# A change to a kernel

A Trainium2 kernel in Tile for eight cores. Each change is traced through the code before it is run; then its result is given, and at the end why.

## The inputs

From the reference program:

~~~python
kernel_name = 'mk_perceiver_d1_seqx_r4_de3200'
~~~

The reference program's inputs, by name, type and shape, before any split over the cores:

~~~text
x: bfloat16 [128, 32, 256]
ctx_1024: bfloat16 [128, 257, 256]
L0_xattn_Wq: bfloat16 [256, 256]
L0_xattn_bq: bfloat16 [256]
L0_xattn_Wk: bfloat16 [256, 256]
L0_xattn_bk: bfloat16 [256]
L0_xattn_Wv: bfloat16 [256, 256]
L0_xattn_bv: bfloat16 [256]
L0_xattn_Wo: bfloat16 [256, 256]
L0_xattn_bo: bfloat16 [256]
L0_attn_q_w: bfloat16 [256, 256]
L0_attn_q_b: bfloat16 [256]
L0_attn_k_w: bfloat16 [256, 256]
L0_attn_k_b: bfloat16 [256]
L0_attn_v_w: bfloat16 [256, 256]
L0_attn_v_b: bfloat16 [256]
L0_attn_o_w: bfloat16 [256, 256]
L0_attn_o_b: bfloat16 [256]
L0_attn_qn_scale: bfloat16 [256]
L0_attn_kn_scale: bfloat16 [256]
L0_ffn_gate_w: bfloat16 [256, 8]
L0_ffn_gate_b: bfloat16 [8]
L0_ffn_w1: bfloat16 [8, 256, 1024]
L0_ffn_b1: bfloat16 [8, 1024]
L0_ffn_w2: bfloat16 [8, 1024, 256]
L0_ffn_b2: bfloat16 [8, 256]
~~~

## The kernel

This version passes the check below. Parts that the changes do not touch are left out, as marked.

~~~python
import ml_dtypes
import numpy as np
import concourse.bass as bass
from concourse import mybir
from concourse.libnrt import PhysicalAddress, get_dma_mask_from_physical, logical_to_physical_core_id
dt = mybir.dt
AF = mybir.ActivationFunctionType
ALU = mybir.AluOpType
AX = mybir.AxisListType
ET = mybir.EngineType
F32, BF, F16 = dt.float32, dt.bfloat16, dt.float16
NCORE = 8
NB = 16
NG = 4
D = 256
H = 16
SL = 64
CAP = 160
SAFE = 140.0
SHIFT = 60.0
STEPS = (1, 4)
HB = 2
def input_shard_spec():
    return {}
class _Pack:
    def __init__(self):
        self.cols, self.at, self.n = [], {}, 0
    def add(self, name, arr):
        a = np.zeros((128, arr.shape[1]), np.float32)
        a[: arr.shape[0]] = arr
        self.at[name] = (self.n, arr.shape[0], arr.shape[1])
        self.cols.append(a)
        self.n += a.shape[1]
    def array(self):
        return np.ascontiguousarray(np.concatenate(self.cols, 1))
# ... lines 36 to 71 left out
def kernel(tc, ins, outs):
# ... lines 73 to 85 left out
    with ExitStack() as st:
        cst = st.enter_context(tc.tile_pool(name="cst", bufs=1))
        wk = st.enter_context(tc.tile_pool(name="wk", bufs=2))
        pp = st.enter_context(tc.tile_pool(name="pp", bufs=1, space=bass.MemoryType.PSUM))
        def ps(dtype=F32, shape=(128, 512), tag="x"):
            return pp.tile(list(shape), dtype, tag=tag, bufs=2, name="ps" + tag)
        def sc_tile():
            return pp.tile([128, 2, 512], F32, tag="sc", bufs=2, name="sc")
        pid = nc.sync.partition_id()
        ct_all = cst.tile([128, K.n], F32, name="ct_all")
        ch_all = cst.tile([128, KH.n], BF, name="ch_all")
        iota = cst.tile([128, 512], F16, name="iota")
        def C(name):
            o, rows, n = K.at[name]
            return ct_all[0:rows, o:o + n]
        identb_t = cst.tile([128, 128], BF, name="identb")
        r4_t = cst.tile([4, K4.n], BF, name="r4")
        def C4(name):
            o, rows, n = K4.at[name]
            return r4_t[0:4, o:o + n]
        def CH(name):
            o, rows, n = KH.at[name]
            return ch_all[0:rows, o:o + n]
        nc.scalar.dma_start(identb_t[:], ibtab[:, :])
        nc.gpsimd.dma_start(ct_all[:], ctab[:, :])
        rmask = cst.tile([4, 8], F32, name="rmask")
# ... lines 112 to 114 left out
        epsb = cst.tile([128, 3], F32, name="epsb")
# ... lines 116 to 119 left out
        onesb = cst.tile([128, 128], BF, name="onesb")
        nc.gpsimd.memset(onesb[:], 1.0)
        def program(exact):
            wnat = {}
            names = ["L0_xattn_Wq", "L0_xattn_Wk", "L0_xattn_Wv", "L0_xattn_Wo", "L0_attn_q_w", "L0_attn_k_w", "L0_attn_v_w", "L0_attn_o_w"]
            def load_w(nm, eng):
                t = cst.tile([128, 2, D], BF, tag="nat", bufs=5, name="nat")
                eng.dma_start(t[:], ins[nm][:, :].rearrange("(t p) c -> p t c", p=128))
                wnat[nm] = t
            xin = cst.tile([128, NG, D], BF, name="xin")
# ... lines 130 to 136 left out
            vrow = cst.tile([16, D], BF, name="vrow")
# ... lines 138 to 142 left out
            ctx = cst.tile([128, NB, 512], BF, name="ctx")
            ctail = cst.tile([16, D], BF, name="ctail")
            def load_ctx(j0, n):
                for j in range(j0, j0 + n):
                    nc.sync.dma_start(ctx[:, j], cv[bass.ds(pid, 1), j // 4, j % 4, 0:256, :].rearrange("o (p t) d -> p (o t d)", t=2))
# ... lines 148 to 154 left out
            bc = cst.tile([128, 3, D], BF, name="bc")
            for i, nm in enumerate(["L0_xattn_bo", "L0_attn_v_b", "L0_attn_o_b"]):
                nc.gpsimd.dma_start(bc[:, i], ins[nm][:].rearrange("(o d) -> o d", o=1).broadcast_to([128, D]))
            gbc = cst.tile([128, 8], BF, name="gbc")
            nc.sync.dma_start(gbc[:], ins["L0_ffn_gate_b"][:].rearrange("(o d) -> o d", o=1).broadcast_to([128, 8]))
            gw_b = cst.tile([128, 2, 8], BF, name="gw_b")
# ... lines 161 to 166 left out
            def load_expert(e, pool, tag):
                bufs = 6 if tag == "P" else 1
                ta, tb_ = {"P": ("P", "P"), "v4": ("v4_0", "v4_1")}.get(tag, (tag + "a", tag + "b"))
                t1 = pool.tile([128, 2, 1024], BF, tag=ta, bufs=bufs, name="w1")
                nc.sync.dma_start(t1[:], ins["L0_ffn_w1"][e].rearrange("(t p) f -> p t f", p=128))
                t2 = pool.tile([128, 8, 256], BF, tag=tb_, bufs=bufs, name="w2")
                nc.sync.dma_start(t2[:], ins["L0_ffn_w2"][e].rearrange("(t p) d -> p t d", p=128))
                we[e] = (t1, t2)
            for e in range(4):
                load_expert(e, cst, "we%d" % e)
            vf = cst.tile([128, 16, 2], F32, name="vf")
            vecT = cst.tile([128, 2, 16], BF, name="vecT")
            p = pp.tile([128, 2, 16], BF, tag="sc", bufs=2, name="pvec")
# ... lines 180 to 183 left out
            p = pp.tile([128, 2, 2], F32, tag="sc", bufs=2, name="pvec")
# ... lines 185 to 187 left out
            gwf = cst.tile([128, 2, 8], F32, name="gwf")
            def wT_ps(nm):
                p = ps(BF, (128, 2, 256))
                for ct in range(2):
                    for ot in range(2):
                        nc.tensor.transpose(p[:, ct, ot * 128:(ot + 1) * 128], wnat[nm][:, ot, ct * 128:(ct + 1) * 128], identb)
                return p
            wT = {}
            def plain_wT(nm):
                t = cst.tile([128, 2, 256], BF, name="T_" + nm)
                nc.vector.tensor_copy(t[:], wT_ps(nm)[:])
                wT[nm] = t
            for nm in names[:3]:
                plain_wT(nm)
            def rsqrt_act(dst, src, bias, scale=1.0):
                nc.scalar.activation(dst, src, AF.Ln, bias=bias, scale=scale)
                nc.scalar.activation(dst, dst, AF.Exp, scale=-0.5)
            def mean_var(src, tag):
                s6 = wk.tile([128, 6], F32, tag="s6" + tag, name="s6")
                mv = wk.tile([128, 2], F32, tag="mv" + tag, name="mv")
                nc.vector.bn_stats(s6[:], src)
                nc.vector.bn_aggr(mv[:], s6[:])
                return mv
            def pair_T(src, tag, pt="s"):
                p = ps(F32, (128, 2, 128), pt)
                for ct in range(2):
                    nc.tensor.transpose(p[:, ct, :], src[:, ct * 128:(ct + 1) * 128], ident)
                hi = wk.tile([128, 2, 128], F16, tag="hi" + tag, name="hi")
                lo = wk.tile([128, 2, 128], F16, tag="lo" + tag, name="lo")
                nc.scalar.copy(hi[:], p[:])
                nc.vector.tensor_sub(lo[:], p[:], hi[:])
                return hi, lo
            def make_q(g):
                mv = mean_var(xin[:, g], "l1")
                rs = wk.tile([128, 1], F32, tag="rs", name="rs")
                rsqrt_act(rs[:], mv[:, 1:2], epsb[:, 0:1])
                xn = wk.tile([128, D], F32, tag="xn", bufs=1, name="xn")
# ... lines 225 to 235 left out
                qfh = wk.tile([128, 2, 128], F16, tag="qfh", name="qfh")
                qfl = wk.tile([128, 2, 128], F16, tag="qfl", name="qfl")
# ... lines 238 to 241 left out
                qh = wk.tile([128, 2, 4, 4, 32], F16, tag="qh", name="qh")
                ql = wk.tile([128, 2, 4, 4, 32], F16, tag="ql", name="ql")
                for par in range(4):
                    m = C("par")[:, par:par + 1]
                    for full, bd in ((qfh, qh), (qfl, ql)):
                        dst, src = bd[:].rearrange("p h b r q -> p (h b) r q")[:, :, par], full[:].rearrange("p h (b q) -> p (h b) q", b=4)
                        if g == 0 and bd is qh:
                            nc.scalar.mul(dst, src, m)
                        else:
                            nc.vector.tensor_scalar(dst, src, m, None, op0=ALU.mult)
                qbd[g] = (qh, ql, qfh, qfl)
                qa = wk.tile([128, 8, 32], F16, tag="qa", bufs=1, name="qa")
                nc.vector.tensor_scalar(qa[:].rearrange("p a q -> p (a q)").bitcast(dt.uint16), qfh[:].rearrange("p h q -> p (h q)").bitcast(dt.uint16), 0x7FFF, None, op0=ALU.bitwise_and)
                qm = wk.tile([128, 8], F32, tag="qm", name="qm")
                nc.vector.tensor_reduce(qm[:], qa[:], axis=AX.X, op=ALU.max)
                qmh = cst.tile([128, 8, 8], F16, name="qmh%d" % g)
# ... lines 258 to 261 left out
            nmax = cst.tile([128, NB], F32, name="nmax")
            scl = cst.tile([128, NB], F32, name="scl")
            def drain(*gens):
                gens = list(gens)
                while gens:
                    for q in list(gens):
                        try:
                            next(q)
                        except StopIteration:
                            gens.remove(q)
# ... lines 272 to 277 left out
            ctT = cst.tile([128, 2, 16], BF, name="ctT")
            nc.vector.tensor_copy(ctT[:], p[:])
            ctR = cst.tile([128, 2, 4, 2, 4, 8], BF, name="ctR")
# ... lines 281 to 288 left out
            ktl = cst.tile([128, 2, 16], F32, name="ktl")
            for hg in range(2):
                nc.vector.tensor_scalar(ktl[:, hg], p[:, hg], vf[:, 1, hg:hg + 1], None, op0=ALU.add)
            kbd32 = cst.tile([128, 2, 16, 8], F32, name="kbd32")
            kbh = cst.tile([128, 2, 16, 8], F16, name="kbh")
            kbl = cst.tile([128, 2, 16, 8], F16, name="kbl")
# ... lines 295 to 300 left out
            def tail(g):
# ... lines 302 to 307 left out
                pm = wk.tile([64, 128], F32, tag="pm", bufs=1, name="pm")
# ... lines 309 to 315 left out
                vb = wk.tile([64, 16, 17], F32, tag="vb", bufs=2, name="vb")
# ... lines 317 to 320 left out
            NVX = 8
            vxs = []
            for i in range(NVX):
                t = cst.tile([128, 2, 16, 17], F32, tag="vx%d" % i, name="vx%d" % i)
                nc.gpsimd.memset(t[:, :, :, 16:17], 1.0)
                vxs.append(t)
            def kv(b2, res):
                cT = wk.tile([128, 2, 2, 256], BF, tag="cT", name="cT")
# ... lines 329 to 336 left out
                kh = wk.tile([128, 2, 2, 256], F16, tag="kh", name="kh")
                kl = wk.tile([128, 2, 2, 256], F16, tag="kl", name="kl")
# ... lines 339 to 345 left out
                def v_proj(b):
                    p = ps(F32, (128, 2, 256))
                    for t in range(2):
                        for kt in range(2):
                            nc.tensor.matmul(p[:, t, :], lhsT=cT[:, kt, b, t * 128:(t + 1) * 128], rhs=wT["L0_xattn_Wv"][:, kt, :], start=kt == 0, stop=kt == 1)
                    vx = vxs[(2 * b2 + b) % NVX]
                    src = p[:].rearrange("p t (h d) -> p (t h) d", h=16)
                    dst = vx[:].rearrange("p t h e -> p (t h) e")[:, :, 0:16]
                    nc.scalar.copy(dst, src)
                v_proj(0)
                yield
                ka = wk.tile([128, 2, 2, 256], F16, tag="ka", bufs=1, name="ka")
# ... lines 358 to 370 left out
                yield
                res.append((kh, kl))
            def scores(n, kh, kl):
                g, bb, b = n // 4, n % 4, n % 2
                qh, ql = qbd[g][:2]
                sc = sc_tile()
                s4 = sc[:].rearrange("p r (h t s) -> p r h t s", h=2, t=2)
                for hg in range(2):
# ... lines 379 to 384 left out
                P = wk.tile([128, 2, 2, 2, 128], F32, tag="P", bufs=6, name="P")
                nc.scalar.activation(P[:].rearrange("p r h t s -> p r (h t s)"), sc[:], AF.Exp, bias=epsb[:, 2:3], scale=scl[:, n:n + 1])
                return P
            xdone = []
            lmin = cst.tile([128, NG], F32, name="lmin")
            lmax = cst.tile([128, NG], F32, name="lmax")
            xb = []
            x1 = [None] * NG
            x2 = cst.tile([128, NG, D], F32, name="x2")
            tb = cst.tile([128, NG, D], BF, name="tb")
            lg = cst.tile([128, NG, 8], F32, name="lg")
            def proj_tok(hi, lo, nm, pt="s"):
                p = ps(F32, (128, 256), pt)
                n = 0
                for src in (hi, lo):
                    for kt in range(2):
                        nc.tensor.matmul(p[:], lhsT=src[:, kt, :], rhs=wT[nm][:, kt, :], start=n == 0, stop=n == 3)
                        n += 1
                return p
            Os = {}
            def xattn_pv(g, Ps, pm, vb):
                O = sc_tile()[:, 0, 0:272].rearrange("p (h e) -> p h e", h=16)
                nc.tensor.matmul(O, lhsT=pm[:], rhs=vb[:], start=True, stop=False, skip_group_check=True)
                k = 0
                for h in range(16):
                    hg, j, par = h // 8, (h % 8) // 4, h % 4
                    for t in range(2):
                        for b in range(4):
                            nc.tensor.matmul(O[32 * b:32 * b + 32, h, :], lhsT=Ps[b][:, j, hg, t, 32 * par:32 * par + 32],
                                             rhs=vxs[(4 * g + b) % NVX][:, t, h, :], start=False, stop=(h == 15 and t == 1), skip_group_check=True)
                        k += 4
                        if k % 20 == 0:
                            yield
                Os[g] = O
                yield
            def xattn_rest(g):
                O = Os[g]
                r = wk.tile([128, 16], F32, tag="r", name="r")
                nc.vector.reciprocal(r[:], O[:, :, 16])
                nc.vector.tensor_reduce(lmin[:, g:g + 1], O[:, :, 16], axis=AX.X, op=ALU.min)
                nc.vector.tensor_reduce(lmax[:, g:g + 1], O[:, :, 16], axis=AX.X, op=ALU.max)
                o = wk.tile([128, 256], F32, tag="o", name="o")
                nc.vector.tensor_tensor(o[:].rearrange("p (h d) -> p h d", h=16), O[:, :, 0:16], r[:].unsqueeze(2).to_broadcast([128, 16, 16]), op=ALU.mult)
                yield
                yield from xattn_proj(g, o)
            def xattn_proj(g, o):
                tag = "x" if xdone and g == 3 else "s"
                hi, lo = pair_T(o, "o", tag)
                yield
                res = wk.tile([128, 256], F32, tag="xb", bufs=1, name="xb")
                nc.gpsimd.tensor_tensor(res[:], xin[:, g], xb[0][:], op=ALU.add)
                y = proj_tok(hi, lo, "L0_xattn_Wo", tag)
                t = wk.tile([128, 256], F32, tag="x1", bufs=3, name="x1")
                nc.vector.tensor_tensor(t[:], y[:], res[:], op=ALU.add)
                x1[g] = t
            def prep2():
                for nm in ("L0_xattn_Wo", "L0_attn_v_w", "L0_attn_o_w"):
                    plain_wT(nm)
                p = ps(F32, (128, 8))
                for kt in range(2):
                    nc.tensor.matmul(p[:], lhsT=onesb[:], rhs=gw_b[:, kt], start=kt == 0, stop=kt == 1)
                for kt in range(2):
                    nc.vector.scalar_tensor_tensor(gwf[:, kt], p[:], -1.0 / D, gw_b[:, kt], op0=ALU.mult, op1=ALU.add)
                p = ps(F32, (128, 256))
                for kt in range(2):
                    nc.tensor.matmul(p[:], lhsT=vecT[:, kt, 2:3].to_broadcast([128, 128]), rhs=wT["L0_xattn_Wo"][:, kt, :], start=kt == 0, stop=kt == 1)
                bo = cst.tile([128, 256], F32, name="bo")
                nc.vector.tensor_tensor(bo[:], p[:], bc[:, 0], op=ALU.add)
                xb.append(bo)
                for i, nm in enumerate(("L0_attn_q_w", "L0_attn_k_w")):
                    p = wT_ps(nm)
                    w2 = cst.tile([128, 2, 2, 256], BF, tag="whl%d" % i, name="w2_%d" % i)
                    nc.vector.tensor_copy(w2[:, 0], p[:])
                    src = w2[:, 0].rearrange("p t (o two) -> p (t o) two", two=2)
                    dst = w2[:, 1].rearrange("p t (o two) -> p (t o) two", two=2)
                    nc.gpsimd.tensor_scalar(dst[:, :, 0:1], src[:, :, 1:2], -1.0, None, op0=ALU.mult)
                    nc.gpsimd.tensor_copy(dst[:, :, 1:2], src[:, :, 0:1])
                    wT[nm] = w2
            v4s = []
            for i in range(2):
                t = cst.tile([128, 4, 16, 17], F32, tag="v4_%d" % i, name="v4_%d" % i)
                nc.gpsimd.memset(t[:], 0.0)
                for b in range(4):
                    nc.gpsimd.memset(t[32 * b:32 * b + 32, b, :, 16:17], 1.0)
                v4s.append(t)
            ps_, pair_T_, proj_tok_ = ps, pair_T, proj_tok
            def self_attn(g):
                def ps(dtype=F32, shape=(128, 512), tag="s"):
                    return ps_(dtype, shape, "x" if xdone and g == 3 else "s")
                def pair_T(src, tag):
                    return pair_T_(src, tag, "x" if xdone and g == 3 else "s")
                def proj_tok(hi, lo, nm):
                    return proj_tok_(hi, lo, nm, "x" if xdone and g == 3 else "s")
                x = x1[g]
                mv = mean_var(x[:], "l2")
                rs = wk.tile([128, 2], F32, tag="rs2", name="rs2")
                rsqrt_act(rs[:, 0:1], mv[:, 1:2], epsb[:, 0:1])
                rsqrt_act(rs[:, 1:2], mv[:, 1:2], epsb[:, 1:2], scale=1.0 + 1e-8)
                ratio = wk.tile([128, 1], F32, tag="ratio", name="ratio")
                rr = wk.tile([128, 1], F32, tag="rr", name="rr")
                nc.vector.reciprocal(rr[:], rs[:, 1:2])
                nc.vector.tensor_tensor(ratio[:], rs[:, 0:1], rr[:], op=ALU.mult)
                z = wk.tile([128, 256], F32, tag="z", bufs=2, name="z")
                nc.vector.tensor_scalar(z[:], x[:], mv[:, 0:1], rs[:, 1:2], op0=ALU.subtract, op1=ALU.mult)
                yield
                p = ps(F32, (128, 2, 128))
                for ct in range(2):
                    nc.tensor.transpose(p[:, ct, :], z[:, ct * 128:(ct + 1) * 128], ident)
                hls = []
                for i in range(2):
                    h2 = wk.tile([128, 2, 128], F16, tag="hi%d" % i, bufs=HB, name="h2")
                    l2 = wk.tile([128, 2, 128], F16, tag="lo%d" % i, bufs=HB, name="l2")
                    for ct in range(2):
                        nc.scalar.mul(h2[:, ct], p[:, ct], vf[:, 5 + i, ct:ct + 1])
                    for ct in range(2):
                        nc.vector.scalar_tensor_tensor(l2[:, ct], p[:, ct], vf[:, 5 + i, ct:ct + 1], h2[:, ct], op0=ALU.mult, op1=ALU.subtract)
                    hls.append((h2, l2))
                hi = wk.tile([128, 2, 128], F16, tag="hiz", name="hi")
                lo = wk.tile([128, 2, 128], F16, tag="loz", name="lo")
                nc.scalar.copy(hi[:], p[:])
                nc.vector.tensor_sub(lo[:], p[:], hi[:])
                yield
                res = []
                for i, nm in enumerate(("L0_attn_q_w", "L0_attn_k_w")):
                    w2 = wT[nm]
                    p = ps(F32, (128, 2, 2, 128), "s")
                    for rot in range(2):
                        for hg in range(2):
                            n = 0
                            for src in hls[i]:
                                for kt in range(2):
                                    nc.tensor.matmul(p[:, rot, hg, :], lhsT=w2[:, rot, kt, hg * 128:(hg + 1) * 128], rhs=src[:, kt, :], start=n == 0, stop=n == 3)
                                    n += 1
                    tt = []
                    for rot in range(2):
                        tab = C(("cos4", "sin4", "cos", "sin")[2 * i + rot])
                        t = wk.tile([128, 2, 4, 32], F32, tag="rt%d" % rot, name="rt")
                        for hg in range(2):
                            nc.vector.scalar_tensor_tensor(
                                t[:, hg], p[:, rot, hg].rearrange("p (b q) -> p b q", b=4),
                                vf[:, (3 + i) if rot == 0 else (8 + i), hg:hg + 1],
                                tab.unsqueeze(1).to_broadcast([128, 4, 32]), op0=ALU.add, op1=ALU.mult)
                        tt.append(t)
                    yield
                    f = wk.tile([128, 2, 4, 32], F32, tag="qk%d" % i, name="qk")
                    nc.gpsimd.tensor_tensor(f[:], tt[0][:], tt[1][:], op=ALU.add)
                    res.append(f)
                p = proj_tok(hi, lo, "L0_attn_v_w")
                vt = wk.tile([128, 256], F32, tag="vt", bufs=1, name="vt")
                nc.vector.scalar_tensor_tensor(vt[:], p[:], ratio[:], bc[:, 1], op0=ALU.mult, op1=ALU.add)
                v4 = v4s[g % 2]
                for b in range(4):
                    s = slice(32 * b, 32 * b + 32)
                    nc.gpsimd.tensor_copy(v4[s, b, :, 0:16], vt[s].rearrange("p (h d) -> p h d", h=16))
                marks.add(("qk", g))
                qf, kf = res
                qb = wk.tile([128, 2, 4, 2, 32], F32, tag="qb", bufs=1, name="qb")
                for par in range(2):
                    nc.scalar.mul(qb[:].rearrange("p h b r q -> p (h b) r q")[:, :, par], qf[:].rearrange("p h b q -> p (h b) q"), C("par2")[:, par:par + 1])
                yield
                scs = [sc_tile(), sc_tile()]
                for hg in range(2):
                    for j in range(4):
                        s = slice(32 * j, 32 * j + 32)
                        for b in range(4):
                            nc.tensor.matmul(scs[j // 2][32 * b:32 * b + 32, j % 2, hg * 64:hg * 64 + 64], lhsT=kf[s, hg, b, :], rhs=qb[s, hg, b], start=True, stop=True, skip_group_check=True)
                w = wk.tile([128, 4, 128], F32, tag="sw", bufs=2, name="sw")
                for i in range(2):
                    nc.vector.tensor_scalar(w[:, 2 * i:2 * i + 2], scs[i][:, :, 0:128], -44.0, None, op0=ALU.max)
                nc.scalar.activation(w[:], w[:], AF.Exp, scale=-1.0)
                nc.scalar.activation(w[:], w[:], AF.Ln, bias=1.0)
                nc.scalar.activation(w[:], w[:], AF.Exp, scale=-1.0)
                yield
                yield
                Ot = sc_tile()[:, 0, 0:272].rearrange("p (j b e) -> p j b e", j=4, b=4)
                for j in range(4):
                    for c in range(4):
                        nc.tensor.matmul(Ot[32 * c:32 * c + 32, j], lhsT=w[:, j, 32 * c:32 * c + 32], rhs=v4[:, :, (c // 2) * 8 + j * 2 + c % 2, :],
                                         start=True, stop=True, skip_group_check=True)
                marks.add(("pv", g))
                Oc = wk.tile([128, 272], F32, tag="rt1", name="Oc")
                Os4 = Oc[:].rearrange("p (j b e) -> p j b e", j=4, b=4)
                nc.scalar.copy(Os4, Ot)
                r = wk.tile([128, 4, 4], F32, tag="r", name="r")
                nc.vector.tensor_scalar(r[:], Os4[:, :, :, 16], 1e-8, None, op0=ALU.add)
                nc.vector.reciprocal(r[:], r[:])
                o = wk.tile([128, 256], F32, tag="o", name="o")
                ov4 = o[:].rearrange("p (g j i d) -> p g j i d", g=2, j=4, i=2)
                for b in range(4):
                    for c in range(4):
                        s = slice(32 * c, 32 * c + 32)
                        eng = nc.gpsimd if (4 * b + c) % 8 in (0, 3, 6) else nc.vector
                        eng.tensor_tensor(ov4[32 * b:32 * b + 32, c // 2, :, c % 2, :], Os4[s, :, b, 0:16],
                                                r[s, :, b].unsqueeze(2).to_broadcast([32, 4, 16]), op=ALU.mult)
                yield
                hi, lo = pair_T(o, "o2")
                yield
                xo = wk.tile([128, 256], F32, tag="xo", bufs=1, name="xo")
                nc.gpsimd.tensor_tensor(xo[:], x[:], bc[:, 2], op=ALU.add)
                y = proj_tok(hi, lo, "L0_attn_o_w")
                nc.vector.tensor_tensor(x2[:, g], y[:], xo[:], op=ALU.add)
                yield
                mv = mean_var(x2[:, g], "l3")
                rs = wk.tile([128, 1], F32, tag="rs3", name="rs3")
                rsqrt_act(rs[:], mv[:, 1:2], epsb[:, 0:1])
                p = ps(F32, (128, 2, 128), "s")
                for ct in range(2):
                    nc.tensor.transpose(p[:, ct, :], x2[:, g, ct * 128:(ct + 1) * 128], ident)
                tT = wk.tile([128, 2, 128], F32, tag="tT", bufs=1, name="tT")
                nc.scalar.copy(tT[:], p[:])
                yield
                nc.vector.tensor_scalar(tb[:, g], x2[:, g], mv[:, 0:1], rs[:], op0=ALU.subtract, op1=ALU.mult)
                p = ps(F32, (128, 8), "s")
                for kt in range(2):
                    nc.tensor.matmul(p[:], lhsT=tT[:, kt, :], rhs=gwf[:, kt, :], start=kt == 0, stop=kt == 1)
                nc.vector.scalar_tensor_tensor(lg[:, g], p[:], rs[:], gbc[:], op0=ALU.mult, op1=ALU.add)
                marks.add(("end", g))
            def exact_group(g):
                steps(make_q(g), 99)
                steps(kvgen(2 * g), 99)
                steps(kvgen(2 * g + 1), 99)
                qh, ql = qbd[g][:2]
                ctr = wk.tile([128, 2, 4, 32], BF, tag="qa", bufs=1, name="ctr")
                for kt in range(2):
                    nc.gpsimd.tensor_copy(ctr[:, kt], ctT[:, kt, 4 * g:4 * g + 4].unsqueeze(2).to_broadcast([128, 4, 32]))
                p = ps(F32, (128, 256))
                for kt in range(2):
                    nc.tensor.matmul(p[:], lhsT=ctr[:, kt].rearrange("p b q -> p (b q)"), rhs=wT["L0_xattn_Wv"][:, kt, :], start=kt == 0, stop=kt == 1)
                vtl = wk.tile([128, 256], F32, tag="vt", bufs=1, name="vtl")
                nc.vector.tensor_copy(vtl[:], p[:])
                o = wk.tile([128, 256], F32, tag="o", name="o")
                for h in range(16):
                    hg, r, hp = h // 8, (h % 8) // 4, h % 4
                    rows = slice(64 * r, 64 * r + 64)
                    sx = sc_tile()[:, 0, 0:257]
                    for b in range(4):
                        kh, kl = kvs[2 * g + b // 2][0]
                        q = slice(32 * b, 32 * b + 32)
                        for i, (kk, qq, kb) in enumerate(((kh, qh, kbh), (kh, ql, kbh), (kl, qh, kbl))):
                            nc.tensor.matmul(sx[q, 0:256], lhsT=qq[rows, hg, b, hp, :], rhs=kk[rows, hg, b % 2, :], start=i == 0, stop=i == 2, skip_group_check=True)
                        for i, (kb, qq) in enumerate(((kbh, qh), (kbh, ql), (kbl, qh))):
                            nc.tensor.matmul(sx[q, 256:257], lhsT=qq[rows, hg, b, hp, :], rhs=kb[rows, hg, 4 * g + b, h % 8:h % 8 + 1], start=i == 0, stop=i == 2, skip_group_check=True)
                    m = wk.tile([128, 1], F32, tag="em", name="em")
                    nc.vector.tensor_reduce(m[:], sx, axis=AX.X, op=ALU.max)
                    nc.vector.tensor_scalar(m[:], m[:], -1.0, None, op0=ALU.mult)
                    P = wk.tile([128, 257], F32, tag="sw", bufs=2, name="eP")
                    nc.scalar.activation(P[:], sx, AF.Exp, bias=m[:])
                    l = wk.tile([128, 1], F32, tag="el", name="el")
                    nc.vector.tensor_reduce(l[:], P[:], axis=AX.X, op=ALU.add)
                    p = ps(F32, (128, 2, 128), "s")
                    for t in range(2):
                        nc.tensor.transpose(p[:, t, :], P[:, t * 128:(t + 1) * 128], ident)
                    pt = wk.tile([128, 2, 128], F32, tag="qk0", name="ept")
                    nc.vector.tensor_copy(pt[:], p[:])
                    O = ps(F32, (128, 17))
                    for b in range(4):
                        for t in range(2):
                            nc.tensor.matmul(O[32 * b:32 * b + 32, :], lhsT=pt[:, t, 32 * b:32 * b + 32], rhs=vxs[(4 * g + b) % NVX][:, t, h, :], start=t == 0, stop=t == 1, skip_group_check=True)
                    c = slice(16 * h, 16 * h + 16)
                    nc.vector.scalar_tensor_tensor(o[:, c], vtl[:, c], P[:, 256:257], O[:, 0:16], op0=ALU.mult, op1=ALU.add)
                    nc.vector.reciprocal(l[:], l[:])
                    nc.vector.tensor_scalar(o[:, c], o[:, c], l[:], None, op0=ALU.mult)
                steps(xattn_proj(g, o), 99)
                steps(self_attn(g), 99)
            mx = wk.tile([128, NG], F32, tag="mx", name="mx")
            ex = wk.tile([128, NG, 8], F32, tag="ex", name="ex")
            cand = wk.tile([128, NG, 8], F32, tag="cand", name="cand")
            idx = wk.tile([128, NG], F32, tag="idx", name="idx")
            gate = wk.tile([128, NG], F32, tag="gate", name="gate")
            tmp = wk.tile([128, NG, 8], F32, tag="tmp", name="tmp")
            rank = cst.tile([128, NG], F32, name="rank")
            ohb = cst.tile([128, NG, 8], BF, name="ohb")
            slot = wk.tile([128, NG], F32, tag="slot", name="slot")
            ov = wk.tile([128, NG], F32, tag="ov", name="ov")
            S, DTp = [None], [None]
            def place(gs, rnd):
                q = slice(gs[0], gs[-1] + 1)
                nc.vector.scalar_tensor_tensor(slot[:, q], idx[:, q], float(SL), rank[:, q], op0=ALU.mult, op1=ALU.add)
                nc.vector.tensor_scalar(ov[:, q], rank[:, q], float(SL * (rnd + 1)), -8192.0, op0=ALU.is_ge, op1=ALU.mult)
                nc.vector.tensor_tensor(slot[:, q], slot[:, q], ov[:, q], op=ALU.add)
                if rnd:
                    nc.vector.tensor_scalar(ov[:, q], rank[:, q], float(SL * rnd), -8192.0, op0=ALU.is_lt, op1=ALU.mult)
                    nc.vector.scalar_tensor_tensor(slot[:, q], slot[:, q], float(-SL * rnd), ov[:, q], op0=ALU.add, op1=ALU.add)
                for g in gs:
                    nc.vector.tensor_scalar(S[0][:, g], iota[:], slot[:, g:g + 1], None, op0=ALU.is_equal)
            def gather(gs):
                for ct in range(2):
                    for g in gs:
                        nc.tensor.matmul(DTp[0][:, ct], lhsT=tb[:, g, ct * 128:(ct + 1) * 128], rhs=S[0][:, g], start=g == 0, stop=g == NG - 1, skip_group_check=True)
            def route(gs):
                q, n = slice(gs[0], gs[-1] + 1), len(gs)
                i8 = C("iota8").unsqueeze(1).to_broadcast([128, n, 8])
                nc.vector.tensor_reduce(mx[:, q], lg[:, q], axis=AX.X, op=ALU.max)
                nc.vector.tensor_tensor(ex[:, q], lg[:, q], mx[:, q].unsqueeze(2).to_broadcast([128, n, 8]), op=ALU.subtract)
                nc.vector.tensor_scalar(cand[:, q], ex[:, q], 0.0, 64.0, op0=ALU.is_lt, op1=ALU.mult)
                nc.vector.tensor_tensor(cand[:, q], cand[:, q], i8, op=ALU.add)
                nc.vector.tensor_reduce(idx[:, q], cand[:, q], axis=AX.X, op=ALU.min)
                nc.vector.tensor_tensor(ohb[:, q], i8, idx[:, q].unsqueeze(2).to_broadcast([128, n, 8]), op=ALU.is_equal)
                rk = ps(F32, (128, n, 8), "s")
                for k, g in enumerate(gs):
                    for g2 in range(g + 1):
                        nc.tensor.matmul(rk[:, k, :], lhsT=(ltfb if g2 == g else onesb[:]), rhs=ohb[:, g2], start=g2 == 0, stop=g2 == g)
                nc.vector.tensor_tensor(tmp[:, q], rk[:], ohb[:, q], op=ALU.mult)
                nc.vector.tensor_reduce(rank[:, q], tmp[:, q], axis=AX.X, op=ALU.add)
                place(gs, 0)
            def routing():
                S[0] = cst.tile([128, NG, 512], BF, tag="whl0", name="S")
                if not exact:
                    route(range(2))
                    yield
                DTp[0] = sc_tile()
                if exact:
                    route(range(NG))
                    gather(range(NG))
                    return
                gather(range(2))
                yield
                for g in range(2, NG):
                    route(range(g, g + 1))
                    gather(range(g, g + 1))
            def chain(*gens):
                for q in gens:
                    yield from q
            def steps(q, n):
                for _ in range(n):
                    if next(q, 0) == 0:
                        return
            kvs = {}
            def kvgen(n):
                res = []
                kvs[n] = res
                yield from kv(n, res)
            rt, marks = routing(), set()
            if exact:
                prep2()
                for g in range(NG):
                    exact_group(g)
            else:
                first_kv = kvgen(0)
                steps(first_kv, 2)
                steps(first_q, 99)
                steps(first_kv, 99)
                live = []
                pv = iter(())
                def step_live():
                    for q in (live[::-1] if xdone else list(live)):
                        if next(q, 0) == 0:
                            live.remove(q)
                for n in range(8):
                    g = n // 2
                    nxt = kvgen(n + 1) if n < 7 else iter(())
                    if n % 2 == 0:
                        Ps = []
                        pmvb = tail(g)
                        if g + 1 < NG:
                            live.append(make_q(g + 1))
                    Ps.append(scores(2 * n, *kvs[n][0]))
                    for i in range(7):
                        if i == 4:
                            Ps.append(scores(2 * n + 1, *kvs[n][0]))
                        steps(nxt, 1)
                        steps(pv, 1)
                        if i in STEPS:
                            step_live()
                    steps(pv, 99)
                    if n % 2 == 0 and n > 0:
                        live.append(chain(xattn_rest(g - 1), self_attn(g - 1)))
                    if n == 0:
                        prep2()
                    if n % 2 == 1:
                        pv = xattn_pv(g, Ps, *pmvb)
                steps(pv, 99)
                xdone.append(1)
                live.append(chain(xattn_rest(3), self_attn(3)))
                due = [("qk", "end"), ("pv", "end")]
                while live:
                    step_live()
                    if due and (due[0][0], 3) in marks and ("end", 1) in marks:
                        due.pop(0)
                        steps(rt, 1)
            b1p = wk.tile([8, 1024], BF, tag="qh", name="b1p")
            nc.sync.dma_start(b1p[:], ins["L0_ffn_b1"][:, :])
            b2p = wk.tile([128, 4, D], BF, tag="ka", bufs=1, name="b2p")
            for e in range(8):
                nc.sync.dma_start(b2p[64 * (e % 2):64 * (e % 2) + 64, e // 2], ins["L0_ffn_b2"][e].rearrange("(o d) -> o d", o=1).broadcast_to([64, D]))
            for e in range(4, 7):
                load_expert(e, wk, "P")
            load_expert(7, cst, "v4")
            b1T = cst.tile([128, 8, 8], BF, name="b1T")
            p = ps(BF, (128, 8, 8), "s")
            for ft in range(8):
                nc.tensor.transpose(p[:, ft, :], b1p[:, ft * 128:(ft + 1) * 128], identb[0:8, 0:8])
            nc.vector.tensor_copy(b1T[:], p[:])
            steps(rt, 99)
            nc.scalar.activation(ex[:], ex[:], AF.Exp)
            nc.vector.tensor_reduce(gate[:], ex[:], axis=AX.X, op=ALU.add)
            nc.vector.reciprocal(gate[:], gate[:])
            warm = wk.tile([1, 1], F32, tag="warm", bufs=1, name="warm")
            nc.scalar.activation(warm[:], ex[0:1, 0, 0:1], AF.Gelu_apprx_tanh)
            cnt = cst.tile([4, 9], F32, name="cnt")
            p = ps(F32, (4, 9))
            if not exact:
                bad = wk.tile([128, 24], F32, tag="bad", bufs=1, name="bad")
                nc.vector.tensor_scalar(bad[:, 0:4], lmin[:], 1e-30, None, op0=ALU.is_lt)
                nc.vector.tensor_scalar(bad[:, 4:8], lmax[:], 1e33, None, op0=ALU.is_gt)
                nc.vector.tensor_scalar(bad[:, 8:24], scl[:], 0.9999, None, op0=ALU.is_lt)
                badr = wk.tile([128, 1], F32, tag="badr", bufs=1, name="badr")
                nc.vector.tensor_reduce(badr[:], bad[:], axis=AX.X, op=ALU.add)
                badb = wk.tile([128, 1], BF, tag="badb", bufs=1, name="badb")
                nc.vector.tensor_copy(badb[:], badr[:])
                nc.tensor.matmul(p[:, 8:9], lhsT=onesb[:, 0:4], rhs=badb[:], start=True, stop=True, skip_group_check=True)
            for g in range(NG):
                nc.tensor.matmul(p[:, 0:8], lhsT=gselb[:, 4 * g:4 * g + 4], rhs=ohb[:, g], start=g == 0, stop=g == NG - 1, skip_group_check=True)
            if exact:
                nc.vector.memset(cnt[:, 8:9], 0.0)
                nc.vector.tensor_copy(cnt[:, 0:8], p[:, 0:8])
            else:
                nc.vector.tensor_copy(cnt[:], p[:])
            cnts = cst.tile([4, 8, 9], F32, name="cnts")
            groups = [list(range(8))]
            with tc.collective(replica_groups=groups, shared_outs=[cnts[:]], sems=1) as cc:
                (recv,) = cc.sems
                inc = cc.remote_dma_broadcast_einops(cnts[:], cnt[:], remote_sem=recv, repeat="R p f -> S p R f")
                cc.wait_inc(recv, inc, acquire=[cnts[:]])
            fin = cst.tile([128, NG, D], BF, tag="vx1", name="fin")
            gk = wk.tile([128, NG], F32, tag="gk", bufs=1, name="gk")
            T = wk.tile([4, 2, 8], F32, tag="T", bufs=1, name="T")
            Tb = wk.tile([4, 2, 8], BF, tag="Tb", bufs=1, name="Tb")
            def positions():
                nc.vector.tensor_reduce(T[:, 0], cnts[:, :, 0:8].rearrange("p r e -> p e r"), axis=AX.X, op=ALU.add)
                cm = wk.tile([4, 8, 8], F32, tag="cm", name="cm")
                nc.vector.tensor_tensor(cm[:], cnts[:, :, 0:8], rmask[:].unsqueeze(2).to_broadcast([4, 8, 8]), op=ALU.mult)
                nc.vector.tensor_reduce(T[:, 1], cm[:].rearrange("p r e -> p e r"), axis=AX.X, op=ALU.add)
                nc.vector.tensor_scalar(Tb[:], T[:], 256.0, None, op0=ALU.min)
                pos = ps(F32, (128, NG, 8))
                for g in range(NG):
                    c = slice(128 * g, 128 * g + 128)
                    nc.tensor.matmul(pos[:, g], lhsT=ltfb, rhs=ohb[:, g], start=True, stop=False)
                    nc.tensor.matmul(pos[:, g], lhsT=C4("tl")[:, c], rhs=Tb[:, 0], start=False, stop=False)
                    nc.tensor.matmul(pos[:, g], lhsT=C4("eq")[:, c], rhs=Tb[:, 1], start=False, stop=True)
                tmp2 = wk.tile([128, NG, 8], F32, tag="tmp2", name="tmp2")
                nc.vector.tensor_tensor(tmp2[:], pos[:], ohb[:], op=ALU.mult)
                nc.vector.tensor_reduce(gk[:], tmp2[:], axis=AX.X, op=ALU.add)
                nc.vector.tensor_scalar(gk[:], gk[:], float(CAP) - 0.5, None, op0=ALU.is_lt)
                nc.vector.tensor_tensor(gk[:], gk[:], gate[:], op=ALU.mult)
            rounds = (CAP + SL - 1) // SL if exact else 1
            for rnd in range(rounds):
                if rnd:
                    place(range(NG), rnd)
                    DTp[0] = sc_tile()
                    gather(range(NG))
                DT = cst.tile([128, 2, 512], BF, tag="vx2", name="DT")
                nc.scalar.copy(DT[:, 0], DTp[0][:, 0])
                nc.vector.tensor_copy(DT[:, 1], DTp[0][:, 1])
                ST = cst.tile([128, NG, 4, 128], BF, tag="whl1", name="ST")
                Y = cst.tile([128, 4, 256], BF, tag="vx0", name="Y")
                hTs = {}
                def st_t(g):
                    p = ps(BF, (128, 4, 128))
                    for q in range(4):
                        nc.tensor.transpose(p[:, q, :], S[0][:, g, q * 128:(q + 1) * 128], identb)
                    nc.vector.tensor_copy(ST[:, g], p[:])
                def ffn_h(e):
                    p = ps(F32, (128, 8, 64))
                    for ft in range(8):
                        for kt in range(2):
                            nc.tensor.matmul(p[:, ft, :], lhsT=we[e][0][:, kt, ft * 128:ft * 128 + 128], rhs=DT[:, kt, e * 64:(e + 1) * 64], start=kt == 0, stop=kt == 1, skip_group_check=True)
                    hT = wk.tile([128, 8, 64], BF, tag="kh" if e % 2 else "kl", name="hT")
                    hb = wk.tile([128, 8, 64], F32, tag="cT", name="hb")
                    nc.vector.tensor_tensor(hb[:], p[:], b1T[:, :, e:e + 1].to_broadcast([128, 8, 64]), op=ALU.add)
                    nc.scalar.activation(hT[:], hb[:], AF.Gelu_apprx_tanh)
                    hTs[e] = hT
                def ffn_y(e0):
                    yp = ps(F32, (128, 256), "s")
                    for ft in range(8):
                        for e in (e0, e0 + 1):
                            nc.tensor.matmul(yp[64 * (e % 2):64 * (e % 2) + 64], lhsT=hTs[e][:, ft, :], rhs=we[e][1][:, ft, :], start=ft == 0, stop=ft == 7, skip_group_check=True)
                    nc.vector.tensor_tensor(Y[:, e0 // 2], yp[:], b2p[:, e0 // 2], op=ALU.add)
                for e in range(0, 8, 2):
                    ffn_h(e)
                    ffn_h(e + 1)
                    st_t(e // 2)
                    if e >= 2:
                        ffn_y(e - 2)
                    if e == 4 and rnd == 0:
                        positions()
                ffn_y(6)
                for g in range(NG):
                    p = ps(F32, (128, 256))
                    for q in range(4):
                        nc.tensor.matmul(p[:], lhsT=ST[:, g, q, :], rhs=Y[:, q, :], start=q == 0, stop=q == 3)
                    dst = fin if rnd == rounds - 1 else x2
                    nc.vector.scalar_tensor_tensor(dst[:, g], p[:], gk[:, g:g + 1], x2[:, g], op0=ALU.mult, op1=ALU.add)
            every = ctx[:].rearrange("p (r a) d -> p r (a d)", r=8)
            ov_ = out[:, :, :].rearrange("(g r jj) q d -> g (jj q) r d", jj=4, r=8)
            if exact:
                with tc.collective(replica_groups=groups, shared_outs=[every], sems=1) as cc:
                    (recv,) = cc.sems
                    inc = cc.remote_dma_broadcast_einops(every, fin[:].rearrange("p g d -> p (g d)"), remote_sem=recv, repeat="R p f -> S p R f")
                    cc.wait_inc(recv, inc, acquire=[every])
                for g in range(NG):
                    nc.sync.dma_start(ov_[g], every[:, :, g * D:(g + 1) * D])
                return None
            with tc.collective(replica_groups=groups, shared_outs=[every], sems=NG) as cc:
                for arm in tc.SwitchCoreId([ET.Pool]):
                    r = arm.logical % NCORE
                    root = arm.logical - r
                    if r == 0:
                        cc.wait_entry_barrier(synchronizes=[every[:, 1:]])
                        for g in range(NG):
                            inc = sum(get_dma_mask_from_physical(logical_to_physical_core_id(root + k, arm.node_id_4), int(arm) % 128).bit_count() for k in range(1, NCORE))
                            cc.wait_inc(cc.sems[g], inc, acquire=[every[:, 1:, g * D:(g + 1) * D]])
                        continue
                    phys = logical_to_physical_core_id(root, arm.node_id_4)
# ... lines 899 to 907 left out
            pre = wk.tile([4, 8, 8], F32, tag="pre", bufs=1, name="pre")
# ... lines 909 to 913 left out
            base = wk.tile([4, 8], F32, tag="base", bufs=1, name="base")
# ... lines 915 to 917 left out
            kept = wk.tile([4, 8, 8], BF, tag="kept", bufs=1, name="kept")
# ... lines 919 to 921 left out
            over = wk.tile([1, 72], F32, tag="over", bufs=1, name="over")
            nc.vector.tensor_scalar(over[:, 0:64], p[0:1, :], float(SL) + 0.5, None, op0=ALU.is_gt)
            nc.vector.tensor_copy(over[:, 64:72], cnts[0:1, :, 8])
            tot = wk.tile([1, 1], F32, tag="tot", bufs=1, name="tot")
            nc.vector.tensor_reduce(tot[:], over[:], axis=AX.X, op=ALU.add)
            flag = cst.tile([1, 1], dt.int32, name="flag")
# ... lines 928 to 933 left out
~~~

## The check

Each version is built for the chip and then run in the instruction-level simulator with its race detector on. The run must end, and the outputs must be finite and agree with the reference within bounds. A version can fail by a data race, a semaphore race, a deadlock, NaN or inf, wrong values, a read of memory that it has not written, or a refusal by the build. The simulator fills memory that was never written with NaN and refuses most reads of bytes that still belong to an earlier tile. Tile gives a tile its slot at its first write; tiles of one tag take their slots in the order in which the code first writes them, while other ready work may be reordered; a deadlock over slots is found when the kernel is built. The race detector takes semaphore waits and drains, with what follows from them, as order. Queue order serves between TensorE's matmuls and transposes, except in the row-tile case below; on another engine it does not order a compute instruction's write after an earlier compute instruction's read, whatever the distance. It also counts as data races, when nothing orders them, two engines on one PSUM bank and 32-partition quadrant, reads included; two matmuls from different row tiles of one tiling mode into one bank and quadrant; and two Pool instructions in which different Q7 cores both read or both write the same 16 partitions, the cores being counted from each operand's start partition. A wait on an engine's compute instruction covers its earlier compute instructions. Most reads of SBUF or PSUM bytes last written under another tensor's name are refused, padding included.

## Change 1, to the kernel above

~~~diff
--- before.py
+++ after.py
@@ -533,6 +533,7 @@
                 vt = wk.tile([128, 256], F32, tag="vt", bufs=1, name="vt")
                 nc.vector.scalar_tensor_tensor(vt[:], p[:], ratio[:], bc[:, 1], op0=ALU.mult, op1=ALU.add)
                 v4 = v4s[g % 2]
+                assert g < 2 or ("pv", g - 2) in marks
                 for b in range(4):
                     s = slice(32 * b, 32 * b + 32)
                     nc.gpsimd.tensor_copy(v4[s, b, :, 0:16], vt[s].rearrange("p (h d) -> p h d", h=16))
@@ -755,9 +756,12 @@
                         pv = xattn_pv(g, Ps, *pmvb)
                 steps(pv, 99)
                 xdone.append(1)
-                live.append(chain(xattn_rest(3), self_attn(3)))
+                last = chain(xattn_rest(3), self_attn(3))
+                live.append(last)
                 due = [("qk", "end"), ("pv", "end")]
                 while live:
+                    if ("pv", 1) in marks:
+                        steps(last, 1)
                     step_live()
                     if due and (due[0][0], 3) in marks and ("end", 1) in marks:
                         due.pop(0)
~~~

### Trace

1. The hunks in order.
 - Hunk 1 adds a Python assert before the `v4` writes. It touches no memory, only `marks`.
 - Hunk 2a names the group 3 chain `last` and puts the same generator in `live`.
 - Hunk 2b adds `steps(last, 1)` before `step_live()` once `("pv", 1)` is in `marks`. No shape, index or tag changes, but the code order of group 3's tiles moves, among them those of tags `qb`, `sc`, `sw`, `tT`, `o`, `xo`, `r`, `rt0/1`, `qk0/1`, `x`.

2. Steps of one chain, counted by its yields.
 - 1 ends after `o`; 2 after `pair_T`; 3 after `z`; 4 after `hls` and `hiz/loz`.
 - 5 and 6 are the two yields of the q/k loop.
 - 7 does `v4`, marks qk and writes `qb`.
 - 8 makes `scs = [sc_tile(), sc_tile()]` and `w`; 9 is empty.
 - 10 does `Ot`, marks pv and writes the second `o`.
 - 11 is `pair_T`, 12 `x2`, 13 `tT`; 14 writes `lg` and marks end.

3. Positions when `while live` begins. `STEPS = (1, 4)` gives two steps per n. Group 0 is appended after n=2 and gets n=3..7, 10 steps. Group 1 is appended after n=4, 6 steps. Group 2 is appended after n=6, 2 steps. Group 3 has 0. The yields of `make_q` are partly left out, but each generator gets its own step, so these counts do not depend on it.

4. First trips. `xdone` is set, so `live[::-1]` runs group 3, then 2, 1, 0. After trip t≤4: g3 = t, g2 = 2+t, g1 = 6+t. Trip 4 runs g3 step 4, g2 step 6, g1 step 10 (marks pv 1) and g0 step 14. The extra step therefore starts at trip 5.

5. Middle trips after the change.
 - Trip 5: g3 5, g3 6, g2 7, g1 11.
 - Trip 6: g3 7, g3 8, g2 8, g1 12.
 - Trip 7: g3 9, g3 10, g2 9, g1 13.
 - Trip 8: g3 11, g3 12, g2 10, g1 14.
 - Trip 9: g3 13, g3 14, g2 11.
 Group 2 then finishes alone at trip 12. A further `steps(last, 1)` on the exhausted generator returns harmlessly.

6. Can the assert fire? Group 2 reaches step 7 at trip 5, and pv 0 was marked by step 10 in the main loop. Group 3 reaches it at trip 6, and pv 1 was marked at trip 4. In `exact_group` the groups run whole, one after another. It holds, so `v4s[1]` is rewritten only after group 1's `Ot` in code order.

7. Is routing pulled too early? `due` needs ("qk", 3) and ("end", 1), both true at trip 8. `S` takes tag `whl0`, the q weights, and group 2 read those by step 5, trip 3. The second `due` fires at trip 9 and takes an `sc` slot for `DTp`. Group 2's `Ot` was written and read at trip 8, and nothing later in the chains takes `sc`. This place is sound.

8. Do tiles held over a yield still fit? `tT` has `bufs=1`, written in 13 and read in 14: g1 at trips 7–8, g3 inside trip 9, g2 at 11–12, with no overlap. `x1` with `bufs=3` is filled for group 3 at trip 3, after group 0's step 12 at trip 2. `sw` has two slots for groups 3 and 2.

9. `qb` is `bufs=1`, written in step 7 by `nc.scalar.mul(qb[:]...)` and read in step 8 by `rhs=qb[s, hg, b]`. Group 2 writes it at trip 5. Group 3's step 7 comes first in trip 6, before group 2's step 8. So `qb`(3) needs the only slot while `qb`(2) still has readers to come. Without the change group 3's step 7 is at trip 7, after group 2's step 8 at trip 6.

10. Could the scheduler resolve that by running group 2's score matmuls early? They write `scs`(2), tag `sc`, `bufs=2`. In code order `scs`(3) precedes `scs`(2), trip 6, and first writes of one tag keep code order. The first write of `scs`(3) reads `qb`(3). The chain closes: `qb`(3) waits for release of `qb`(2); that waits for the matmuls into `scs`(2); those wait their turn behind `scs`(3); that waits for `qb`(3). Reordering other ready work cannot cut it, since every edge is a slot, tag-order or data edge.

11. Weighing. The assert and the routing marks hold. The `qb`/`sc` cycle depends only on code order, so it is met on every schedule, at the build, before any value is computed. The expected result is a slot deadlock while the kernel is built.

Verdict before the run: it deadlocks (chance of passing: 4 in 100).

### Result

The version deadlocked.

~~~text
concourse.bass_interp.DeadlockException: Deadlock detected!
Tile w1_2934 (needed by I-2935, InstDMACopy from kernel.py::171) is waiting for a slot of tag 'v4_0' of pool 'cst' (bufs=1); all of that tag's slots are held by v4_0_309.
Tile w2_2936 (needed by I-2937, InstDMACopy from kernel.py::173) is waiting for a slot of tag 'v4_1' of pool 'cst' (bufs=1); all of that tag's slots are held by v4_1_315.
Tile qb_2638 (needed by I-2639, InstActivation from kernel.py::544) is waiting for a slot of tag 'qb' (without tag= or offset=, a tile's tag is its name) of pool 'wk' (bufs=1); all of that tag's slots are held by qb_2615.
Tile xo_2886 (needed by I-2887, InstTensorTensor from kernel.py::584) is waiting for a slot of tag 'xo' (without tag= or offset=, a tile's tag is its name) of pool 'wk' (bufs=1); all of that tag's slots are held by xo_2787.
If the tiles on a line above must be live at the same time, raise bufs= for their tag or give some of them another tag.
Core 0, ins I-2643, InstMatmult from kernel.py::551 deadlocked waiting for instruction I-2639, InstActivation from kernel.py::544 to complete in instruction I-2643
Core 0, ins I-2643, InstMatmult from kernel.py::551 deadlocked waiting for instruction I-2640, InstActivation from kernel.py::544 to complete in instruction I-2643
Core 0, ins I-2644, InstMatmult from kernel.py::551 deadlocked waiting for instruction I-2643, InstMatmult from kernel.py::551 to start in instruction I-2644
Core 0, ins I-2645, InstMatmult from kernel.py::551 deadlocked waiting for instruction I-2643, InstMatmult from kernel.py::551 to start in instruction I-2645
Core 0, ins I-2646, InstMatmult from kernel.py::551 deadlocked waiting for instruction I-263
~~~

## Trying a fix

Steps 9 and 10 found this. `qb_2638` is group 3's tile, `qb_2615` group 2's; matmul I-2643 waits for I-2639 and I-2640, the writes of `qb_2638`. The message is cut at I-263. The extra step must start only after group 2's score matmuls are in the code; the mark `("pv", 2)` ensures that without more space.

~~~diff
--- before.py
+++ after.py
@@ -761,5 +761,5 @@
                 due = [("qk", "end"), ("pv", "end")]
                 while live:
-                    if ("pv", 1) in marks:
+                    if ("pv", 2) in marks:
                         steps(last, 1)
                     step_live()
~~~

Up to trip 8 the chains keep their old order, with qb(3) at trip 7 after group 2's scores at trip 6. From trip 9 group 3 takes steps 9 and 10, then 11 to 14 by trip 11. `xo` and `tT` are each written and read before group 2 takes theirs. Routing's second step moves from trip 10 to trip 9, where no later chain step takes `sc`. A hidden second cycle remains possible but unlikely; no space is added. Chance of passing: 92 in 100.

The patched version passed the check.

The run confirms that starting the extra steps on `("pv", 2)` ends the deadlock; it did not go to a chip. The patch cures the fault but waits longer than the `qb` edge needs: group 3 ends at trip 11, against 9 in change 1. "must start only after" is too strong: a second `qb` slot would break the same edge, space permitting. A mark set after the score matmuls of step 8 would allow extras from trip 7. Neither was run, nor the assert alone.

## Why change 1 failed

A tile of a `bufs=1` tag holds its slot until its last reader is done, and first writes of one tag keep code order; both are the stated Tile rules. They decide the case because the later group's tile is written, in code order, before the earlier group's readers, and those readers cannot be moved ahead of it: they write `sc` tiles whose turn comes after group 3's, and the first writes of group 3's `sc` tiles read `qb`(3). Before the change one step per trip kept group 3 behind group 2, so each group's score matmuls stood in the code before the next group's `qb` write.

On a chip. The build stops while the instructions are being ordered, so no program exists and nothing reaches a chip.

The trace in hindsight. Steps 9 and 10 decided it, and they hold. The message settles the `qb` half of step 10's cycle by naming both tiles. It also shows the matmul of line 551 waiting for the writes of `qb_2638`. That `scs`(2) must wait behind `scs`(3) follows from the code and the tag-order rule; the printed part of the report lists no `sc` slot wait. The report is a slot deadlock with no assertion error, in line with step 6, and the patched version kept the assert and passed. Its second routing step falls at trip 9, the trip that step 7 gives, though with group 3 less far ahead. No step rested on a left-out line, as step 3 counts one step per generator whatever `make_q` yields.

To carry over. When a change advances one generator faster than its siblings, tabulate for each tag whose slots can all be held over a yield which group writes a tile and which still has to read one. Where the later tile's first write now precedes the earlier tile's readers in the code, check whether those readers can still run first; they cannot if they write tiles of another tag that must wait behind a tile that needs the later write.
